# A change to a kernel

A Trainium2 kernel in raw Bass. Each change is traced through the code before it is run; then its result is given, and at the end why.

## The inputs

From the reference program:

~~~python
kernel_name = 'mk_metaformer_d2_conv_nchw128_r4_430bcb'
~~~

The reference program's inputs, by name, type and shape:

~~~text
x: float32 [8, 32, 16, 16]
L0_conv_freq_weights: float32 [32]
L0_conv_wq: float32 [32, 32]
L0_conv_bq: float32 [32]
L0_conv_wk: float32 [32, 32]
L0_conv_bk: float32 [32]
L0_conv_wv: float32 [32, 32]
L0_conv_bv: float32 [32]
L0_conv_wo: float32 [32, 32]
L0_conv_bo: float32 [32]
L0_ffn_ffn_w1: float32 [33, 19, 32, 128]
L0_ffn_ffn_b1: float32 [33, 19, 128]
L0_ffn_ffn_w2: float32 [33, 19, 128, 32]
L0_ffn_ffn_b2: float32 [33, 19, 32]
L0_ffn_wq: float32 [33, 19, 32, 32]
L0_ffn_wk: float32 [33, 19, 32, 32]
L0_ffn_wv: float32 [33, 19, 32, 32]
L0_ffn_wo: float32 [33, 19, 32, 32]
L0_ffn_attn_mask: bool [33, 19]
L0_ffn_ffn_mask: bool [33, 19]
L1_conv_w_off: float32 [54, 32, 3, 3]
L1_conv_b_off: float32 [54]
L1_conv_w: float32 [32, 32, 3, 3]
L1_conv_b: float32 [32]
L1_conv_gamma: float32 [32]
L1_conv_beta: float32 [32]
L1_ffn_gate_w: float32 [16, 32]
L1_ffn_gate_b: float32 [16]
L1_ffn_weight1: float32 [16, 33, 128]
L1_ffn_weight2: float32 [16, 129, 32]
~~~

## The kernel

This version passes the check below. Parts that the changes do not touch are left out, as marked.

~~~python
import concourse.bass as bass
from concourse import mybir
from contextlib import ExitStack
import numpy as np
B, C, H, W = 8, 32, 16, 16
N = H * W
P = 128
BP = P // C
J = B // BP
F = J * N
NH = N // P
STEPS, OPS = 33, 19
HID = 128
DG, K = 2, 3
TAPS = K * K
CG = C // DG
GK = DG * TAPS
# ... lines 18 to 26 stand in the diff
WINBANK = (5, 1)
WROWS = 8
SROWS = 4
NSTART = H + 1
MID = (SROWS - 1) / 2
SBLK = 2 * W
KBG = TAPS * BP * DG
# ... lines 34 to 41 stand in the diff
XROWS = SROWS + H + 4
K3 = 3
f32 = mybir.dt.float32
i32 = mybir.dt.int32
u32 = mybir.dt.uint32
ALU = mybir.AluOpType
ACT = mybir.ActivationFunctionType
AX = mybir.AxisListType
def constants():
# ... lines 51 to 53 left out
    cols["center"] = np.eye(P) - cols["mean"]
# ... lines 55 to 78 left out
def step_codes():
    return np.broadcast_to(4 * np.arange(STEPS)[None, :] - NONE, (OPS, STEPS)).astype(np.float32)
class Chain:
    def __init__(self, eng, sem):
        self.eng, self.sem, self.n = eng, sem, 0
# ... lines 84 to 87 left out
def metaformer_kernel(nc, a, out):
# ... lines 89 to 91 left out
    def sb(name, shape, dt=f32):
        return ctx.enter_context(nc.sbuf_tensor(name, shape, dt))
    sems = {}
    def sem(name):
        if name not in sems:
            sems[name] = ctx.enter_context(nc.semaphore(name))
        return sems[name]
    with ctx:
        cst = sb("cst", [P, NCST])
        NFIRST = CA["eps"][1]
        def const(name):
            return cst[:, CA[name][0]:CA[name][1]]
        ident, meanm, center, fold, ones, repl = (
            const(n) for n in ("ident", "mean", "center", "fold", "ones", "repl"))
        zero = cst[:, CA["base"][1] - 1:CA["base"][1]]
# ... lines 107 to 112 stand in the diff
        a4s = sb("a4s", [P, 4, C])
        a4t = sb("a4t", [P, 4, P])
        r4 = sb("r4", [P, 4, P])
        acol = sb("acol", [P, 4])
        bvrow = sb("bvrow", [P, C])
        q_sb = sb("q_sb", [P, F])
        k_sb = sb("k_sb", [P, F])
        v_sb = sb("v_sb", [P, J * NH, P])
        negmax = sb("negmax", [P, B, NH])
        att = sb("att", [P, F])
        masks = sb("masks", [OPS, 2, STEPS], i32)
        codes = sb("codes", [OPS, STEPS])
        table = sb("table", [OPS, 2, STEPS + TPAD])
        nexts_op = sb("nexts_op", [OPS, STEPS + 1], i32)
        nexts = sb("nexts", [1, OPS * (STEPS + 1)], i32)
        top = sb("top", [1, 8])
        topi = sb("topi", [1, 8], u32)
        rs4 = sb("rs4", [P, 4, C])
        w1 = sb("w1", [P, 2, HID])
        w2b1 = sb("w2b1", [HID, 2, C + 1])
        b2 = sb("b2", [P, 2])
# ... lines 134 to 142 left out
        xwin = sb("xwin", [P, J, XROWS, W])
# ... lines 144 to 158 left out
        probs = smatT[:, :, :, :, :].rearrange("p r k g n -> p (r k g n)")[:, 0:4 * F].rearrange(
            "p (r h m) -> p r h m", r=4, h=NH)
        probsT = early[:, 0:B * F].rearrange("p (r h m) -> p r h m", r=B, h=NH)
        relu = smatT[:, :, :, :, :].rearrange("p r k g n -> p (r k g n)")[:, 0:BP * F].rearrange(
# ... lines 163 to 166 left out
        bn = sb("bn", [P, 9])
# ... lines 168 to 179 left out
        rest = sb("rest", [P, N])
        pm = sb("pm", [P, N])
        pmT = sb("pmT", [P, NH, P])
        ut = sb("ut", [P, J * NH, P])
        pooled = sb("pooled", [P, E, BP, J])
        stacked = sb("stacked", [P, E // BP, BP, B])
        hid = sb("hid", [HID, E * B])
        eo = sb("eo", [P, BP, C])
        eoT = sb("eoT", [P, C])
# ... lines 189 to 195 stand in the diff
        for n in ATT:
            sem("r_" + n)
        loop_sems = range(sem(LOOP[0]).num, sem("r_" + ATT[-1]).num + 1)
        assert len(loop_sems) == len(LOOP) + len(ATT)
        for n in ("l_pick", "go_pe", "go_act", "go_sp", "clear_pe", "clear_act"):
            sem(n)
        load_sems = []
        for p in range(2):
            first = sem("l_w1_%d" % p).num
            sem("l_w2_%d" % p)
            sem("l_b2_%d" % p)
            load_sems.append(range(first, sem("l_attn_w_%d" % p).num + 1))
            assert len(load_sems[p]) == 4
        block = ctx.enter_context(nc.Block())
        def dr(name):
            return a[name]
        def every_pair(ap):
            return ap.unsqueeze(0).broadcast_to([BP, *ap.shape])
# ... lines 214 to 216 left out
        def att_pe(pe, px, weights, u_half=None, clock=None):
            S = lambda n: sem(px + n)
            wq_, wk_, wv_, wo_ = weights
            def project(bank, w, j):
                nc.tensor.matmul(ps[:, bank, 0:N], w, u[:, j * N:(j + 1) * N], start=True, stop=True).then_inc(S("proj"), 1)
            def scores(ts):
                for h in range(NH):
                    for t in ts:
                        j, bp = t // BP, t % BP
                        rows, q0 = slice(C * bp, C * bp + C), j * N + h * P
# ... lines 227 to 270 left out
            else:
                for bank, w in ((0, wq_), (2, wk_)):
                    nc.tensor.matmul(ps[:, bank, :], w, u[:, :], start=True, stop=True).then_inc(S("proj"), 1)
# ... lines 274 to 311 left out
        def att_act(act, px, bk):
# ... lines 313 to 330 left out
            def reciprocals(j):
                half = slice(j * N, j * N + N)
                act.wait_ge(S("su"), j + 1)
                total = ps[:, 4, 0:N] if j and px == "a_" else ps[:, 2, half]
                nc.scalar.activation(rstd[:, half], total, ACT.Ln).then_inc(S("ln"), 1)
                act.wait_ge(S("ln"), j + 1)
                nc.scalar.activation(rstd[:, half], rstd[:, half], ACT.Exp, scale=-1.0).then_inc(S("re"), 1)
# ... lines 338 to 348 left out
        def table_step(link, t):
            am, fm_ = masks[:, 0, :], masks[:, 1, :]
            t0, t1 = table[:, 0, :], table[:, 1, :]
            if t == 0:
                link.eng.wait_ge(sem("ld_m"), 48)
                link(nc.vector.memset(table[:, :, STEPS:], 0.0))
                link(nc.vector.tensor_tensor(t1[:, 0:STEPS], am, fm_, ALU.max))
                link(nc.vector.scalar_tensor_tensor(out=t0[:, 0:STEPS], in0=am, scalar=2.0, in1=codes[:, :],
                                                    op0=ALU.mult, op1=ALU.add))
            elif t == 1:
                link(nc.vector.tensor_tensor(t0[:, 0:STEPS], t0[:, 0:STEPS], fm_, ALU.add))
                link(nc.vector.tensor_tensor(t0[:, 0:STEPS], t0[:, 0:STEPS], t1[:, 0:STEPS], ALU.mult))
            elif t < 5:
                for n in (2 * (t - 2), 2 * (t - 2) + 1):
                    d, (src_, dst) = 1 << n, ((t0, t1) if n % 2 == 0 else (t1, t0))
                    link(nc.vector.tensor_tensor(dst[:, 0:STEPS], src_[:, 0:STEPS], src_[:, d:d + STEPS], ALU.min))
            elif t == 5:
                nc.vector.tensor_scalar(nexts_op[:, :], t0[:, 0:STEPS + 1], float(NONE), None,
                                        ALU.add).then_inc(sem("table_op"), 1)
        def att_dve(dve, px, bq, bv, between=None):
            S = lambda n: sem(px + n)
            def queries(j, count):
                half = slice(j * N, j * N + N)
                dve.wait_ge(S("proj"), count)
                nc.vector.tensor_scalar(q_sb[:, half], ps[:, 0, 0:N] if halves else ps[:, 0, half], bq, QSCALE,
                                        ALU.add, ALU.mult).then_inc(S("q"), 1)
# ... lines 375 to 382 left out
            def attended(j):
                half = slice(j * N, j * N + N)
                dve.wait_ge(S("av"), j + 1)
                dve.wait_ge(S("re"), j + 1)
                nc.vector.tensor_tensor(att[:, half], ps[:, 3 if j else 7, 0:N], rstd[:, half],
                                        ALU.mult).then_inc(S("att"), 1)
            halves = px == "a_"
            queries(0, 1)
            if between:
                between()
# ... lines 393 to 400 left out
            else:
                nc.vector.tensor_tensor(v_sb[:, :, :].rearrange("p i (g c) -> p (i g) c", c=C),
                                        ps[:, 7, :].rearrange("p (i c) -> p i c", c=C),
                                        bv.unsqueeze(1).broadcast_to([P, J * NH * BP, C]),
                                        ALU.add).then_inc(S("v"), 1)
# ... lines 406 to 411 left out
            attended(0)
            attended(1)
        def keep_clock(n, bank, weights=meanm, data=cst[:, 0:N]):
            for _ in range(n):
                nc.tensor.matmul(ps[:, bank, 0:N], weights, data, start=True, stop=True)
        def keep_long(n, bank):
            for _ in range(n):
                nc.tensor.matmul(ps[:, bank, :], meanm, cst[:, 0:2 * N], start=True, stop=True)
# ... lines 420 to 431 stand in the diff
                nc.tensor.matmul(ps[:, VBANK[j], 0:N], meanm, sq[:, j * N:(j + 1) * N],
                                 start=True, stop=True).then_inc(sem("norm_var"), 1)
            keep_clock(fills, bank)
        def norm_act(act, i, eps, shift=0.0):
            for j in range(J):
                act.wait_ge(sem("norm_c"), J * (i - 1) + j + 1)
                nc.scalar.activation(sq[:, j * N:(j + 1) * N], ps[:, CBANK[j], 0:N], ACT.Square, bias=shift).then_inc(sem("norm_sq"), 1)
            for j in range(J):
                half = slice(j * N, j * N + N)
                act.wait_ge(sem("norm_var"), J * (i - 1) + j + 1)
                nc.scalar.activation(rstd[:, half], ps[:, VBANK[j], 0:N], ACT.Ln, bias=eps).then_inc(sem("norm_ln"), 1)
                act.wait_ge(sem("norm_ln"), J * (i - 1) + j + 1)
                nc.scalar.activation(rstd[:, half], rstd[:, half], ACT.Exp, scale=-0.5).then_inc(sem("norm_rstd"), 1)
        def norm_dve(dve, i, j):
            dve.wait_ge(sem("norm_rstd"), J * (i - 1) + j + 1)
            return ps[:, CBANK[j], 0:N], rstd[:, j * N:(j + 1) * N]
        def recurrent(eng, body):
            cur = eng.alloc_register("cur")
            op = eng.alloc_register("op")
# ... lines 451 to 460 stand in the diff
                eng.reg_add(at, at, cur)
                ati = eng.snap(at, min_val=0, max_val=OPS * (STEPS + 1) - 1)
                eng.load(code, nexts[0:1, bass.ds(ati, 1)])
                eng.reg_alu(cur, code, 2, ALU.logical_shift_right)
# ... lines 465 to 504 stand in the diff
                    sem("l_w1_%d" % p), 16)
# ... lines 506 to 522 stand in the diff
                pe.sem_clear(sem("clear_pe"))
            def attention(self, pe, wi, p):
# ... lines 525 to 532 stand in the diff
                for g in range(BP):
                    rows = slice(C * g, C * g + C)
                    nc.tensor.matmul(ps[:, g, :], w1[rows, p, :], u[rows, :],
                                     start=True, stop=True).then_inc(sem("l_hid"), 1)
                pe.wait_ge(sem("l_w2_%d" % p), 16)
                pe.wait_ge(sem("l_b2_%d" % p), 16)
                pe.wait_ge(sem("l_rc"), 1)
                nc.tensor.matmul(ps[0:1, 5, 0:C], rcol[:, :], w2, start=True, stop=False)
                nc.tensor.matmul(ps[0:1, 5, 0:C], b2[0:C, p:p + 1], ident[0:C, 0:C],
                                 start=False, stop=True).then_inc(sem("l_col"), 1)
                for g in range(BP):
                    pe.wait_ge(sem("l_relu_dve" if g % 2 else "l_relu_act"), g // 2 + 1)
                    last = nc.tensor.matmul(ps[C * g:C * g + C, 4, :], w2, relu[:, g, :],
# ... lines 546 to 570 stand in the diff
                for g in (0, 2):
                    act.wait_ge(sem("l_hid"), g + 1)
# ... lines 573 to 590 stand in the diff
                for g in range(BP):
                    rows = slice(C * g, C * g + C)
                    last = nc.vector.tensor_copy(r4[rows, :, rows], rs4[rows, :, :])
                last.then_inc(sem("r_w"), 1)
                att_dve(dve, "r_", zero, None)
# ... lines 596 to 602 stand in the diff
                    nc.vector.tensor_scalar(relu[:, g, :], ps[:, g, :], w2b1[:, p, C:C + 1], 0.0,
                                            ALU.add, ALU.max).then_inc(sem("l_relu_dve"), 1)
# ... lines 605 to 641 stand in the diff
            link(nc.vector.max_index(topi[:, :], top[:, :], ps[0:1, 5, 0:OPS]))
            dve.sem_inc(sem("go_sp"), 1)
            dve.sem_inc(sem("go_pe"), 1)
            dve.sem_inc(sem("go_act"), 1)
        def by_fit(eng, fit_run, wide_run):
            eng.wait_ge(sem("c_fit"), 1)
            fits = eng.alloc_register("fits")
            eng.load(fits, fiti[0:1, 0:1])
            with eng.If_cmp(fits, 0, "IS_NE"):
                fit_run(eng)
            with eng.If_cmp(fits, 0, "IS_EQ"):
# ... lines 653 to 687 left out
        def relu_later(act, jh):
            act.wait_ge(sem("p_ax"), jh)
            nc.scalar.activation(tx[:, jh, :, :], tx[:, jh, :, :], ACT.Relu, bias=1.0, scale=-1.0).then_inc(sem("p_tx"), 1)
        def sigmoid_mask(dve, link, jh):
            dve.wait_ge(sem("c_me"), jh + 1)
            m = msk[:, jh, :]
            link(nc.vector.tensor_scalar(m, m, 1.0, None, ALU.add))
            link(nc.vector.reciprocal(m, m))
        def row_weights(dve, jh):
# ... lines 697 to 700 left out
            nc.vector.scalar_tensor_tensor(out=ty[:, jh, :, :], in0=disty[:, jh, :, :], scalar=-1.0 if jh else 1.0,
                                           in1=msk[:, jh, :].unsqueeze(2).broadcast_to([P, KBG, SROWS]),
                                           op0=ALU.mult, op1=ALU.mult).then_inc(sem("s_ty"), 1)
        def tent_y(act):
# ... lines 705 to 708 left out
            nc.scalar.activation(d, d, ACT.Relu, bias=1.0, scale=-1.0).then_inc(sem("s_ay"), 1)
# ... lines 710 to 712 left out
        def relu_x(act):
            act.wait_ge(sem("s_ax"), 1)
            nc.scalar.activation(tx[:, 0, :, :], distx[:, :, :], ACT.Relu, bias=1.0, scale=-1.0).then_inc(sem("s_tx"), 1)
        def window_transposes(jh, bank, part=range(12)):
            j, t0 = jh // NH, -SROWS if jh % NH == 0 else 5
            for i in part:
                t = t0 + i
                n = 2 * SROWS if t + SROWS < NSTART else SROWS
                rows = xwin[:, j, SROWS + t:SROWS + t + n, :].rearrange("p r c -> p (r c)")
                last = nc.tensor.transpose(ps[0:n * W, bank + i // 4, (i % 4) * P:(i % 4 + 1) * P], rows, ident)
            return last
        def keep_windows(copy, jh, bank, done):
            got = ps[:, bank:bank + 3, :].rearrange("p b (s x) -> p (b s) x", x=P)
            for g in range(DG):
                rows, chans = slice(64 * g, 64 * g + 64), slice(CG * g, CG * g + CG)
# ... lines 728 to 736 left out
        def step_weights(n, part=slice(0, K3)):
            jh, ki = n // K, n % K
            count = part.stop - part.start
            us = slice(BP * DG * (K * ki + part.start), BP * DG * (K * ki + part.stop))
            shape = [P, count * BP * DG, SROWS, W]
            return nc.vector.tensor_tensor(
                smat[:, n % 3, BP * part.start:BP * part.stop, :].rearrange("p u (g r c) -> p (u g) r c", g=DG, c=W),
                ty[:, jh, us, :].unsqueeze(3).broadcast_to(shape), tx[:, jh, us, :].unsqueeze(2).broadcast_to(shape),
                ALU.mult)
# ... lines 746 to 765 left out
        def fit_act(act):
# ... lines 767 to 772 left out
            for n in range(NSTEP):
# ... lines 774 to 777 left out
                bank = 3 * (n % 2)
                nc.scalar.activation(smatT[:, n % 2, :, :, :].rearrange("p k g n -> p (k g n)"),
                                     ps[:, bank:bank + 3, :].rearrange("p b n -> p (b n)"),
# ... lines 781 to 790 left out
        def fit_pe(pe):
            def transposes(n):
                bank = 3 * (n % 2)
# ... lines 794 to 797 left out
                for u in range(K * BP):
                    if n == 0 and u % BP == 0:
                        pe.wait_ge(sem("f_w0"), u // BP + 1)
                    last = nc.tensor.transpose(ps[:, bank + u // BP, (u % BP) * P:(u % BP + 1) * P],
                                               smat[:, n % 3, u, :], ident)
                last.then_inc(sem("f_tr"), 1)
            def products(n):
# ... lines 805 to 809 left out
                for blk in range(P // SBLK):
                    cols = slice(blk * SBLK, (blk + 1) * SBLK)
# ... lines 812 to 826 left out
            keep_clock(2, 0)
# ... lines 828 to 837 left out
        def wide_dve(dve):
# ... lines 839 to 845 left out
            for jh in range(J * NH):
                o = om[:, jh, 0, :].rearrange("p (k b g) -> p k b g", b=BP, g=DG)
                link(nc.vector.tensor_tensor(
                    o, o, const("widen").rearrange("p (k g) -> p k g", g=DG).unsqueeze(2).broadcast_to([P, TAPS, BP, DG]),
                    ALU.add))
# ... lines 851 to 855 left out
            for n, (jh, ki, g, w_) in enumerate(WIDE):
                if n % WJH == 0:
                    if jh:
                        sigmoid_mask(dve, link, jh)
                    for w in range(2):
# ... lines 861 to 866 left out
                        link(nc.vector.tensor_tensor(tyw[:, w, jh, :, :], distw[:, w, :, :],
                                                     msk[:, jh, :].unsqueeze(2).broadcast_to(shape), ALU.mult))
# ... lines 869 to 872 left out
                us = slice(K * BP * ki, K * BP * (ki + 1))
# ... lines 874 to 876 left out
                nc.vector.tensor_tensor(smat[:, n % 3, :, :].rearrange("p u (r c) -> p u r c", c=W),
                                        rows.unsqueeze(3).broadcast_to(shape), colw.unsqueeze(2).broadcast_to(shape),
                                        ALU.mult).then_inc(sem("w_w"), 1)
# ... lines 880 to 882 left out
        def wide_act(act):
# ... lines 884 to 893 left out
            for n, (jh, ki, g, w_) in enumerate(WIDE):
                if n % WJH == 0:
                    for w in range(2):
# ... lines 897 to 900 left out
                        nc.scalar.activation(d, d, ACT.Relu, bias=1.0, scale=-1.0).then_inc(sem("w_ay"), 1)
# ... lines 902 to 907 left out
        def wide_pe(pe):
            pe.wait_ge(sem("f_xta"), DG * (J * NH - 1))
            for j in range(J):
                for w in range(2):
                    last = nc.tensor.transpose(
                        ps[:, 2 + j, w * P:(w + 1) * P],
                        xwin[:, j, XTOP + WROWS * w:XTOP + WROWS * w + WROWS, :].rearrange("p r c -> p (r c)"), ident)
# ... lines 915 to 949 left out
        def _(sp):
            for j in range(J):
                sp.dma_start(x[:, j * N:(j + 1) * N], dr("x")[:, j * N:(j + 1) * N]).then_inc(sem("ld_x%d" % j), 16)
            sp.dma_start(a4[:, :, :], every_pair(dr("L0_conv_w4"))).then_inc(sem("ld_a"), 16)
            sp.dma_start(acol[:, :], every_pair(dr("L0_conv_col"))).then_inc(sem("ld_a"), 16)
            sp.dma_start(bvrow[:, :], dr("L0_conv_bv").partition_broadcast(P)).then_inc(sem("ld_a"), 16)
            sp.dma_start(masks[:, 0, :], dr("L0_ffn_attn_mask")).then_inc(sem("ld_m"), 16)
            sp.dma_start(masks[:, 1, :], dr("L0_ffn_ffn_mask")).then_inc(sem("ld_m"), 16)
            sp.dma_start(codes[:, :], dr("codes")).then_inc(sem("ld_m"), 16)
            sp.wait_ge(sem("table_op"), 1)
            sp.dma_start(nexts[0:1, :].rearrange("a (o s) -> a o s", o=OPS), nexts_op[:, :]).then_inc(sem("table"), 16)
            sp.wait_ge(sem("table"), 16)
            recurrent(sp, SPBody())
            for j in range(J):
                half = slice(j * N, j * N + N)
                sp.wait_ge(sem("out_ready"), j + 1)
                sp.dma_start(out[:, half], fin[:, half]).then_inc(sem("stored"), 16)
            sp.wait_ge(sem("stored"), 16 * J)
        @block.gpsimd
        def _(pool):
# ... lines 970 to 974 left out
            pool.dma_start(woff_n[:, :], dr("L1_conv_w_off").rearrange("o c a b -> o (c a b)")).then_inc(sem("ld_c"), 16)
            pool.dma_start(wc_n[:, :], dr("L1_conv_w").rearrange("o c a b -> o (c a b)")).then_inc(sem("ld_c"), 16)
            pool.dma_start(gw_n[:, :], dr("L1_ffn_gate_w")).then_inc(sem("ld_c"), 16)
            pool.dma_start(boff[:, :], dr("L1_conv_b_off").partition_broadcast(P)).then_inc(sem("ld_c"), 16)
            pool.dma_start(ccol[:, :], every_pair(dr("L1_conv_col"))).then_inc(sem("ld_d"), 16)
            pool.dma_start(gb[:, :], dr("L1_ffn_gate_b").rearrange("(e k) -> e k", k=1).unsqueeze(1).broadcast_to(
                [E, B, 1])).then_inc(sem("ld_d"), 16)
            w1_ = dr("L1_ffn_weight1").rearrange("(q g) d h -> g d q h", g=BP)
            for g in range(BP):
                pool.dma_start(ew1[C * g:C * g + C, :, :], w1_[g, 0:C, :, :]).then_inc(sem("ld_d"), 16)
            pool.dma_start(eb1[:, :], dr("L1_ffn_weight1")[:, C, :]).then_inc(sem("ld_d"), 16)
            w2_ = dr("L1_ffn_weight2").rearrange("e h o -> h e o")
            pool.dma_start(ew2[:, :, :], w2_[0:HID, :, :]).then_inc(sem("ld_d"), 16)
            pool.dma_start(eb2[:, :], dr("L1_ffn_weight2")[:, HID, :]).then_inc(sem("ld_d"), 16)
            pool.wait_ge(sem("b_u"), 3)
            nc.gpsimd.memset(xwin[:, :, 0:XTOP, :], 0.0).then_inc(sem("zero_x"), 1)
            nc.gpsimd.memset(xwin[:, :, XTOP + H:, :], 0.0).then_inc(sem("zero_x"), 1)
            nc.gpsimd.memset(xt[:, :, :, :, :], 0.0).then_inc(sem("zero_x"), 1)
            for g in range(DG):
                other = slice(CG * (1 - g), CG * (1 - g) + CG)
                nc.gpsimd.memset(xtw[:, :, g, :, :, other], 0.0).then_inc(sem("zero_x"), 1)
            tents_pool(pool)
        @block.scalar
        def _(act):
            act.dma_start(cst[:, 0:NFIRST], dr("cst")[:, 0:NFIRST]).then_inc(sem("ld_norm"), 16)
            act.dma_start(cst[:, NFIRST:], dr("cst")[:, NFIRST:]).then_inc(sem("ld_cst"), 16)
# ... lines 1001 to 1008 left out
            for g in range(BP):
                rows = slice(C * g, C * g + C)
# ... lines 1011 to 1020 left out
            def exp_mask(jh):
                act.wait_ge(sem("c_oms"), jh + 1)
                nc.scalar.activation(msk[:, jh, :], om[:, jh, 2, :], ACT.Exp, scale=-1.0).then_inc(sem("c_me"), 1)
# ... lines 1024 to 1040 left out
            link(nc.scalar.activation(bn[:, 2:3], ps[:, 1, 0:1], ACT.Ln, bias=eps5))
            nc.scalar.activation(bn[:, 3:4], bn[:, 2:3], ACT.Exp, scale=-0.5).then_inc(sem("c_rs"), 1)
            act.wait_ge(sem("c_stat"), 4)
            norm_act(act, 4, eps5, bn[:, 8:9])
# ... lines 1045 to 1052 left out
        def _(pe):
            pe.wait_ge(sem("warm"), 1)
            keep_clock(3, 5, sq[:, 0:P], sq[:, 0:N])
            pe.wait_ge(sem("ld_norm"), 16)
            norm_pe(pe, 1, lambda j: (sem("ld_x%d" % j), 16), 2)
# ... lines 1058 to 1062 left out
                    nc.tensor.transpose(ps[0:C, 2, tap * OCH:(tap + 1) * OCH].rearrange("c (t k g) -> c t g k", t=3, g=DG),
                                        woff_n[:, tap::TAPS], ident[0:OCH, 0:OCH])
                for tap in range(TAPS):
                    nc.tensor.transpose(ps[0:C, 3, tap * C:(tap + 1) * C], wc_n[:, tap::TAPS], ident[0:C, 0:C])
                nc.tensor.transpose(ps[0:C, 4, 0:E], gw_n[:, :], ident[0:E, 0:E]).then_inc(sem("c_w"), 1)
            att_pe(pe, "a_", [a4t[:, n, :] for n in range(4)], "a_u", keep_clock)
            norm_pe(pe, 2, lambda j: (sem("a_x"), j + 1), 2)
            pe.wait_ge(sem("b_u"), 1)
            nc.tensor.matmul(ps[0:1, 5, 0:C], u[0:C, 0:1], ident[0:C, 0:C], start=True, stop=True).then_inc(sem("b_col"), 1)
# ... lines 1072 to 1080 stand in the diff
                ki, kj = tap // K, tap % K
                to, frm, n = max(0, 1 - kj), max(0, kj - 1), W - abs(kj - 1)
                for bp in range(BP):
                    rows = slice(C * bp, C * bp + C)
                    for j in range(J):
                        o = ps[OPAD * j:OPAD * j + OPAD, bp, 0:N].rearrange("o (r c) -> o r c", c=W)
                        last = nc.tensor.matmul(o[:, :, to:to + n], woff[rows, tap, :],
                                                xwin[rows, j, XTOP - 1 + ki:XTOP - 1 + ki + H, frm:frm + n],
# ... lines 1089 to 1106 left out
            keep_clock(2, 4)
            pe.wait_ge(sem("f_xtd"), DG)
            window_transposes(3, WINBANK[1]).then_inc(sem("c_xt"), 1)
            keep_clock(4, 4)
            def to_end():
                keep_clock(4, 4)
# ... lines 1113 to 1115 left out
                nc.tensor.matmul(ps[:, 1, 0:1], fold, bn[:, 1:2], start=True, stop=True).then_inc(sem("c_fold"), 1)
                keep_clock(5, 4)
                def shift():
                    pe.wait_ge(sem("c_stat"), 3)
                    nc.tensor.matmul(ps[:, 5, 0:1], center, bn[:, 7:8], start=True, stop=True).then_inc(sem("c_fold"), 1)
                norm_pe(pe, 4, lambda j: (sem("c_xn"), j + 1), 2, 4, shift)
# ... lines 1122 to 1138 left out
                keep_clock(2, 4)
# ... lines 1140 to 1143 left out
                keep_clock(1, 4)
# ... lines 1145 to 1151 left out
                keep_clock(1, 1)
# ... lines 1153 to 1167 left out
                keep_clock(1, 1)
# ... lines 1169 to 1180 left out
        def _(dve):
            nc.vector.memset(sq[:, 0:N], 0.0).then_inc(sem("warm"), 1)
            link = Chain(dve, sem("d_main"))
            def weights_of_1():
# ... lines 1185 to 1188 left out
                for g in range(BP):
                    rows = slice(C * g, C * g + C)
# ... lines 1191 to 1193 left out
            for j in range(J):
                centered, scale = norm_dve(dve, 1, j)
                nc.vector.scalar_tensor_tensor(out=u[:, j * N:(j + 1) * N], in0=centered, scalar=acol[:, 0:1], in1=scale,
                                               op0=ALU.mult, op1=ALU.mult).then_inc(sem("a_u"), 1)
# ... lines 1198 to 1202 left out
            for j in range(J):
                half = slice(j * N, j * N + N)
                dve.wait_ge(sem("a_wo"), j + 1)
                nc.vector.scalar_tensor_tensor(out=x[:, half], in0=ps[:, j, 0:N], scalar=acol[:, 3:4], in1=x[:, half],
                                               op0=ALU.add, op1=ALU.add).then_inc(sem("a_x"), 1)
            centered, scale = norm_dve(dve, 2, 0)
            for cols in (FIRST, REST):
                nc.vector.tensor_tensor(u[:, cols], centered[:, cols], scale[:, cols], ALU.mult).then_inc(sem("b_u"), 1)
            dve.wait_ge(sem("b_col"), 1)
# ... lines 1212 to 1219 stand in the diff
                for j in range(J):
                    last = nc.vector.tensor_copy(gwt[C * g:C * g + C, j, :, g, j], ps[0:C, 4, 0:E])
            last.then_inc(sem("c_wd"), 1)
            nc.vector.tensor_copy(ebcol[:, :].rearrange("p (e b) -> p e b", b=B),
# ... lines 1224 to 1230 stand in the diff
            for bp in (1, 3):
                dve.wait_ge(sem("c_omc"), bp + 1)
                nc.vector.tensor_copy(omc[:, bp, :], ps[:, bp, 0:N]).then_inc(sem("c_omd"), 1)
            def offsets(jh):
                j, h = jh // NH, jh % NH
                dve.wait_ge(sem("c_om"), h + 1)
                got = ps[:, OMBANK[h], :].rearrange("p (b j o) -> p b j o", b=BP, j=J)[:, :, j, :]
                nc.vector.tensor_tensor(om[:, jh, :, :].rearrange("p t (k b g) -> p b (t k) g", b=BP, g=DG),
                                        got[:, :, 0:OCH].rearrange("p b (x g) -> p b x g", g=DG),
                                        offb[:, :].rearrange("p (x g) -> p x g", g=DG).unsqueeze(1).broadcast_to(
                                            [P, BP, OCH // DG, DG]),
                                        ALU.add).then_inc(sem("c_oms"), 1)
# ... lines 1243 to 1257 left out
            first_weights(slice(0, 1))
# ... lines 1259 to 1261 left out
            first_weights(slice(1, 2))
            first_weights(slice(2, K3))
# ... lines 1264 to 1266 left out
            link(nc.vector.bn_stats(stats[:, :], ps[:, 7, :]))
            nc.vector.bn_aggr(agg[:, :], stats[:, :]).then_inc(sem("c_stat"), 1)
            dve.wait_ge(sem("c_fold"), 1)
            link(nc.vector.tensor_tensor(bn[:, 0:1], agg[:, 0:1], ps[:, 0, 0:1], ALU.subtract))
            nc.vector.scalar_tensor_tensor(out=bn[:, 1:2], in0=bn[:, 0:1], scalar=bn[:, 0:1], in1=agg[:, 1:2],
                                           op0=ALU.mult, op1=ALU.add).then_inc(sem("c_stat"), 1)
            link(nc.vector.tensor_tensor(bn[:, 5:6], ps[:, 0, 0:1], ccol[:, 0:1], ALU.add))
            link(nc.vector.tensor_tensor(bn[:, 6:7], ccol[:, 0:1], bn[:, 5:6], ALU.subtract))
            dve.wait_ge(sem("c_rs"), 1)
# ... lines 1276 to 1282 stand in the diff
                                           op0=ALU.mult, op1=ALU.add).then_inc(sem("c_stat"), 1)
            scaled(1)
            dve.wait_ge(sem("c_fold"), 3)
            nc.vector.tensor_copy(bn[:, 8:9], ps[:, 5, 0:1]).then_inc(sem("c_stat"), 1)
            dve.wait_ge(sem("c_stat"), 4)
            for j in range(J):
                centered, scale = norm_dve(dve, 4, j)
                nc.vector.scalar_tensor_tensor(out=u[:, j * N:(j + 1) * N], in0=centered, scalar=bn[:, 8:9], in1=scale,
                                               op0=ALU.add, op1=ALU.mult).then_inc(sem("e_u"), 1)
            dve.wait_ge(sem("e_lg"), 1)
            link(nc.vector.max(ltop[:, :], ps[:, 0, 0:N]))
            link(nc.vector.tensor_scalar(lnm[:, 0:1], ltop[:, 0:1], gb[:, 0:1], -1.0, ALU.add, ALU.mult))
            nc.vector.tensor_tensor(lnm[:, 1:2], lnm[:, 0:1], gb[:, 0:1], ALU.add).then_inc(sem("e_max"), 1)
# ... lines 1296 to 1299 left out
            nc.vector.scalar_tensor_tensor(out=pm[:, :], in0=pr[:, :], scalar=lnm[:, 3:4], in1=mask[:, :],
                                           op0=ALU.mult, op1=ALU.mult).then_inc(sem("e_pm"), 1)
# ... lines 1302 to 1305 left out
            for j in range(J):
                last = nc.vector.tensor_tensor(pooled[:, :, :, j], both[:, j, :, :, j],
                                               const("ownc").unsqueeze(1).broadcast_to([P, E, BP]), ALU.mult)
            last.then_inc(sem("e_in"), 1)
            dve.wait_ge(sem("e_sel"), 3)
            nc.vector.tensor_tensor(stacked[:, :, :, :].rearrange("p q g b -> p q g b"),
                                    ps[:, 5, 0:E * B].rearrange("p (q g b) -> p q g b", g=BP, b=B),
                                    const("ownc").unsqueeze(1).unsqueeze(3).broadcast_to([P, E // BP, BP, B]),
                                    ALU.mult).then_inc(sem("e_in"), 1)
            dve.wait_ge(sem("e_mlp"), 2)
            link(nc.vector.tensor_tensor(eo[:, :, :], ps[:, 7, 0:BP * C].rearrange("p (g o) -> p g o", g=BP),
                                         const("owne").unsqueeze(2).broadcast_to([P, BP, C]), ALU.mult))
            link(nc.vector.tensor_reduce(eoT[:, :], eo[:, :, :].rearrange("p g o -> p o g"), AX.X, ALU.add))
            for j in range(J):
                nc.vector.tensor_tensor(eol[:, j, :, :], eoT[:, :].unsqueeze(1).broadcast_to([P, BP, C]),
                                        const("own")[:, j * BP:(j + 1) * BP].unsqueeze(2).broadcast_to([P, BP, C]),
                                        ALU.mult).then_inc(sem("e_ol"), 1)
            for j in range(J):
                half = slice(j * N, j * N + N)
                dve.wait_ge(sem("e_y"), j + 1)
                nc.vector.scalar_tensor_tensor(out=fin[:, half], in0=ps[:, 2 + j, 0:N], scalar=bn[:, 7:8], in1=x[:, half],
                                               op0=ALU.add, op1=ALU.add).then_inc(sem("out_ready"), 1)
def pair_major(v):
    return np.asarray(v).reshape(BP, J, C, N).transpose(0, 2, 1, 3).reshape(P, F)
def kernel(**inputs):
# ... lines 1331 to 1341 left out
    inputs["L0_ffn_w4"] = np.concatenate([inputs.pop("L0_ffn_" + n) for n in ("wq", "wk", "wv", "wo")], -1)
    b1 = np.asarray(inputs.pop("L0_ffn_ffn_b1"))
    inputs["L0_ffn_ffn_w2b1"] = np.concatenate([inputs.pop("L0_ffn_ffn_w2"), b1[..., None]], -1)
    for name, v in inputs.items():
# ... lines 1346 to 1348 left out
        elif name in ("L0_ffn_w4", "L0_ffn_ffn_w1", "L0_ffn_ffn_w2b1", "L0_ffn_ffn_b2"):
# ... lines 1350 to 1352 left out
    out = nc.dram_tensor("out", (P, F), f32, kind="ExternalOutput").ap()
    metaformer_kernel(nc, aps, out)
    res = _run(nc, [arrays], core_ids=[0]).results[0]["out"]
    return np.ascontiguousarray(res.reshape(BP, C, J, H, W).transpose(0, 2, 1, 3, 4)).reshape(B, C, H, W)
~~~

## The check

Each version is built for the chip and then run in the instruction-level simulator with its race detector on. The run must end, and the outputs must be finite and agree with the reference within bounds. A version can fail by a data race, a semaphore race, a deadlock, NaN or inf, wrong values, a read of memory that it has not written, or a refusal by the build. The simulator fills memory that was never written with NaN and refuses most reads of bytes that still belong to an earlier tile.

## Change 1, to the kernel above

~~~diff
--- before.py
+++ after.py
@@ -18,9 +18,9 @@
 OCH = 3 * GK
 E, TOPK = 16, 8
 QSCALE = float(C) ** -0.5
-NEST = (3, 3, 2)
-assert 2 * NEST[0] * NEST[1] * NEST[2] >= STEPS
-NONE = 4 * STEPS
+ROUNDS = (STEPS + 1) // 2
+NONE = 256
+assert NONE >= 4 * STEPS
 TPAD = 32
 TAKEN = -3e38
 OMBANK = (4, 0)
@@ -34,8 +34,7 @@
 ACT_COPIES = (1, 2, 6)
 CBANK, VBANK = (6, 7), (0, 1)
 FIRST, REST = slice(0, 1), slice(1, N)
-FILL = (0, 1)
-LONG = 3
+LONG = 1
 OPAD = 64
 CENTER = TAPS // 2
 XTOP = SROWS + 2
@@ -107,6 +106,7 @@
         eps6, eps5 = cst[:, CA["eps"][0]:CA["eps"][0] + 1], cst[:, CA["eps"][0] + 1:CA["eps"][1]]
         x = sb("x", [P, F])
         u = sb("u", [P, F])
+        xs = sb("xs", [P, F])
         sq = sb("sq", [P, F])
         rstd = sb("rstd", [P, F])
         a4 = sb("a4", [P, 4, C])
@@ -189,7 +189,7 @@
         eol = sb("eol", [P, J, BP, C])
         fin = sb("fin", [P, F])
         ps = ctx.enter_context(nc.psum_tensor("ps", [P, 8, 512], f32))
-        LOOP = ["l_col", "l_done", "l_hc", "l_rc", "l_hid", "l_relu_act", "l_relu_dve", "l_ffn", "l_h"]
+        LOOP = ["l_col", "l_done", "l_hc", "l_rc", "l_hid", "l_relu_act", "l_relu_dve", "l_ffn", "l_h", "l_xs"]
         ATT = ["w", "proj", "q", "k", "v", "sc", "mx", "ex", "pt", "pta", "ptd", "su", "ln", "re", "av", "att", "wo", "fin"]
         for n in LOOP:
             sem(n)
@@ -420,12 +420,12 @@
         def keep_warm(n, bank):
             for _ in range(n):
                 nc.tensor.matmul(ps[0:C, bank, 0:2 * C], meanm[:, 0:C], cst[:, 0:2 * C], start=True, stop=True)
-        def norm_pe(pe, i, ready, fills, bank=5, between=None):
+        def norm_pe(pe, i, ready, fills, bank=5, between=None, src=x):
             for j in range(J):
                 if j and between:
                     between()
                 pe.wait_ge(*ready(j))
-                nc.tensor.matmul(ps[:, CBANK[j], 0:N], center, x[:, j * N:(j + 1) * N],
+                nc.tensor.matmul(ps[:, CBANK[j], 0:N], center, src[:, j * N:(j + 1) * N],
                                  start=True, stop=True).then_inc(sem("norm_c"), 1)
             for j in range(J):
                 pe.wait_ge(sem("norm_sq"), J * (i - 1) + j + 1)
@@ -451,10 +451,10 @@
             code = eng.alloc_register("code")
             at = eng.alloc_register("at")
             wi = eng.alloc_register("wi")
-            live = eng.alloc_register("live")
+            stride = eng.alloc_register("stride")
             has_att = eng.alloc_register("has_att")
             has_ffn = eng.alloc_register("has_ffn")
-            def fetch():
+            def fetch(p):
                 body.start(eng)
                 eng.load(op, topi[0:1, 0:1])
                 eng.reg_mul(at, op, STEPS + 1)
@@ -465,40 +465,33 @@
                 if body.loads:
                     eng.reg_mul(wi, cur, OPS)
                     eng.reg_add(wi, wi, op)
+                    eng.reg_alu(wi, wi, STEPS * OPS - 1, ALU.min)
+                    body.load(eng, wi, p)
                 eng.reg_add(cur, cur, 1)
             eng.reg_mov(cur, 0)
-            eng.reg_mov(live, 1)
-            fetch()
-            with eng.Fori(0, NEST[0]), eng.If_cmp(live, 1, "IS_EQ"), \
-                    eng.Fori(0, NEST[1]), eng.If_cmp(live, 1, "IS_EQ"), eng.Fori(0, NEST[2]):
+            eng.reg_mov(stride, 1)
+            fetch(0)
+            with eng.Fori(0, ROUNDS, stride):
                 for p in range(2):
-                    with eng.If_cmp(live, 1, "IS_EQ"):
-                        with eng.If_cmp(code, NONE, "IS_LT"):
-                            body.begin(eng)
-                            eng.reg_alu(has_ffn, code, 1, ALU.bitwise_and)
-                            eng.reg_alu(has_att, code, 2, ALU.bitwise_and)
-                            with eng.If_cmp(has_att, 0, "IS_NE"):
-                                body.attention(eng, wi, p)
-                            with eng.If_cmp(has_ffn, 0, "IS_NE"):
-                                body.ffn(eng, wi, p, fetch)
-                            with eng.If_cmp(has_ffn, 0, "IS_EQ"):
-                                body.no_ffn(eng, p, fetch)
-                        with eng.If_cmp(code, NONE, "IS_GE"):
-                            body.finish(eng)
-                            eng.reg_mov(live, 0)
+                    with eng.If_cmp(code, NONE, "IS_LT"):
+                        body.begin(eng, p)
+                        eng.reg_alu(has_ffn, code, 1, ALU.bitwise_and)
+                        eng.reg_alu(has_att, code, 2, ALU.bitwise_and)
+                        with eng.If_cmp(has_att, 0, "IS_NE"):
+                            body.attention(eng, wi, p)
+                        with eng.If_cmp(has_ffn, 0, "IS_NE"):
+                            body.ffn(eng, p, fetch)
+                        with eng.If_cmp(has_ffn, 0, "IS_EQ"):
+                            body.no_ffn(eng, p, fetch)
+                eng.reg_alu(stride, code, 8, ALU.logical_shift_right)
+                eng.reg_mul(stride, stride, ROUNDS)
+                eng.reg_add(stride, stride, 1)
         class SPBody:
             loads = True
             def start(self, sp):
                 sp.wait_ge(sem("go_sp"), 1)
                 sp.sem_clear(sem("go_sp"))
-            def begin(self, sp):
-                pass
-            def attention(self, sp, wi, p):
-                i = sp.snap(wi, min_val=0, max_val=STEPS * OPS - 1)
-                w4 = dr("L0_ffn_w4")[bass.ds(i, 1), :, :].rearrange("o c d -> (o c) d")
-                sp.dma_start(rs4[:, :, :].rearrange("p a c -> p (a c)"), every_pair(w4)).then_inc(
-                    sem("l_attn_w_%d" % p), 16)
-            def ffn(self, sp, wi, p, fetch):
+            def load(self, sp, wi, p):
                 i = sp.snap(wi, min_val=0, max_val=STEPS * OPS - 1)
                 step = lambda name: dr("L0_ffn_ffn_" + name)[bass.ds(i, 1)]
                 sp.dma_start(w1[:, p, :], every_pair(step("w1").rearrange("o c d -> (o c) d"))).then_inc(
@@ -506,17 +499,23 @@
                 sp.dma_start(w2b1[:, p, :], step("w2b1").rearrange("o c d -> (o c) d")).then_inc(sem("l_w2_%d" % p), 16)
                 sp.dma_start(b2[:, p:p + 1], every_pair(step("b2").rearrange("o (c k) -> (o c) k", k=1))).then_inc(
                     sem("l_b2_%d" % p), 16)
-                fetch()
+            def begin(self, sp, p):
+                pass
+            def attention(self, sp, wi, p):
+                i = sp.snap(wi, min_val=0, max_val=STEPS * OPS - 1)
+                w4 = dr("L0_ffn_w4")[bass.ds(i, 1), :, :].rearrange("o c d -> (o c) d")
+                sp.dma_start(rs4[:, :, :].rearrange("p a c -> p (a c)"), every_pair(w4)).then_inc(
+                    sem("l_attn_w_%d" % p), 16)
+            def ffn(self, sp, p, fetch):
+                fetch(1 - p)
             def no_ffn(self, sp, p, fetch):
-                fetch()
-            def finish(self, sp):
-                pass
+                fetch(1 - p)
         class PEBody:
             loads = False
             def start(self, pe):
                 pe.wait_ge(sem("go_pe"), 1)
                 pe.sem_clear(sem("go_pe"))
-            def begin(self, pe):
+            def begin(self, pe, p):
                 pe.wait_ge(sem("c_wa"), 2 * BP)
                 pe.wait_ge(sem("c_wd"), 1)
                 pe.wait_ge(sem("clear_pe"), 1)
@@ -525,8 +524,7 @@
                 pe.wait_ge(sem("r_w"), 1)
                 att_pe(pe, "r_", [r4[:, n, :] for n in range(4)])
                 pe.wait_ge(sem("r_fin"), 1)
-            def ffn(self, pe, wi, p, fetch):
-                keep_clock(FILL[p], 7)
+            def ffn(self, pe, p, fetch):
                 w2 = w2b1[:, p, 0:C]
                 pe.wait_ge(sem("l_w1_%d" % p), 16)
                 nc.tensor.matmul(ps[:, 6, 0:1], w1[0:C, p, :], u[0:C, 0:1], start=True, stop=True).then_inc(sem("l_hc"), 1)
@@ -546,25 +544,22 @@
                                             start=True, stop=True)
                 last.then_inc(sem("l_ffn"), 1)
                 keep_long(LONG, 7)
-                fetch()
+                fetch(1 - p)
             def no_ffn(self, pe, p, fetch):
                 nc.tensor.matmul(ps[0:1, 5, 0:C], u[0:C, 0:1], ident[0:C, 0:C],
                                  start=True, stop=True).then_inc(sem("l_col"), 1)
-                fetch()
-            def finish(self, pe):
-                norm_pe(pe, 3, lambda j: (sem("b_x"), j + 1), 0)
-                keep_long(LONG + 1, 5)
+                fetch(1 - p)
         class ACTBody:
             loads = False
             def start(self, act):
                 act.wait_ge(sem("go_act"), 1)
                 act.sem_clear(sem("go_act"))
-            def begin(self, act):
+            def begin(self, act, p):
                 act.wait_ge(sem("clear_act"), 1)
                 act.sem_clear(sem("clear_act"))
             def attention(self, act, wi, p):
                 att_act(act, "r_", 0.0)
-            def ffn(self, act, wi, p, fetch):
+            def ffn(self, act, p, fetch):
                 act.wait_ge(sem("l_w2_%d" % p), 16)
                 act.wait_ge(sem("l_hc"), 1)
                 nc.scalar.activation(rcol[:, :], ps[:, 6, 0:1], ACT.Relu, bias=w2b1[:, p, C:C + 1]).then_inc(sem("l_rc"), 1)
@@ -573,18 +568,20 @@
                     nc.scalar.activation(relu[:, g, :], ps[:, g, :], ACT.Relu,
                                          bias=w2b1[:, p, C:C + 1]).then_inc(sem("l_relu_act"), 1)
                 act.sem_inc(sem("l_done"), 1)
-                fetch()
+                fetch(1 - p)
             def no_ffn(self, act, p, fetch):
                 act.sem_inc(sem("l_done"), 1)
-                fetch()
-            def finish(self, act):
-                pass
+                fetch(1 - p)
         class DVEBody:
             loads = False
             def start(self, dve):
                 pass
-            def begin(self, dve):
-                pass
+            def begin(self, dve, p):
+                dve.wait_ge(sem("l_xs"), J)
+                dve.sem_clear(loop_sems)
+                dve.sem_clear(load_sems[1 - p])
+                dve.sem_inc(sem("clear_pe"), 1)
+                dve.sem_inc(sem("clear_act"), 1)
             def attention(self, dve, wi, p):
                 dve.wait_ge(sem("l_attn_w_%d" % p), 16)
                 dve.wait_ge(sem("zero_r4"), 1)
@@ -596,7 +593,7 @@
                 dve.wait_ge(sem("r_wo"), J)
                 nc.vector.tensor_copy(u[:, :].rearrange("p (j n) -> p j n", j=J), ps[:, 0:J, 0:N]).then_inc(sem("r_fin"), 1)
                 dve.wait_ge(sem("r_fin"), 1)
-            def ffn(self, dve, wi, p, fetch):
+            def ffn(self, dve, p, fetch):
                 dve.wait_ge(sem("l_w2_%d" % p), 16)
                 def hidden(g):
                     dve.wait_ge(sem("l_hid"), g + 1)
@@ -605,37 +602,31 @@
                 hidden(1)
                 self.pick(dve)
                 hidden(3)
-                fetch()
+                fetch(1 - p)
                 dve.wait_ge(sem("l_b2_%d" % p), 16)
                 dve.wait_ge(sem("l_ffn"), 1)
+                for j in range(J):
+                    half = slice(j * N, j * N + N)
+                    nc.vector.scalar_tensor_tensor(out=xs[:, half], in0=ps[:, 4, half], scalar=b2[:, p:p + 1],
+                                                   in1=x[:, half], op0=ALU.add, op1=ALU.add).then_inc(sem("l_xs"), 1)
                 nc.vector.tensor_scalar(u[:, :], ps[:, 4, :], b2[:, p:p + 1], None, ALU.add).then_inc(sem("l_h"), 1)
                 dve.wait_ge(sem("l_h"), 1)
-                self.end(dve, p)
+                dve.wait_ge(sem("l_done"), 1)
             def no_ffn(self, dve, p, fetch):
                 self.pick(dve)
-                fetch()
-                self.end(dve, p)
+                fetch(1 - p)
+                summed()
+                for name in ("w1", "w2", "b2"):
+                    dve.wait_ge(sem("l_%s_%d" % (name, p)), 16)
+                dve.wait_ge(sem("l_done"), 1)
             def pick(self, dve):
                 dve.wait_ge(sem("l_col"), 1)
                 pick_op(dve, "l_pick")
                 dve.sem_clear(sem("l_pick"))
-            def end(self, dve, p):
-                dve.wait_ge(sem("l_done"), 1)
-                dve.sem_clear(loop_sems)
-                dve.sem_clear(load_sems[p])
-                dve.sem_inc(sem("clear_pe"), 1)
-                dve.sem_inc(sem("clear_act"), 1)
-            def finish(self, dve):
-                for j in range(J):
-                    half = slice(j * N, j * N + N)
-                    nc.vector.tensor_tensor(x[:, half], x[:, half], u[:, half], ALU.add).then_inc(sem("b_x"), 1)
-                dve.wait_ge(sem("zero_x"), 5)
-                for j in range(J):
-                    centered, scale = norm_dve(dve, 3, j)
-                    nc.vector.scalar_tensor_tensor(out=xwin[:, j, XTOP:XTOP + H, :],
-                                                   in0=centered.rearrange("p (r c) -> p r c", r=H), scalar=0.0,
-                                                   in1=scale.rearrange("p (r c) -> p r c", r=H),
-                                                   op0=ALU.max, op1=ALU.mult).then_inc(sem("c_u"), 1)
+        def summed():
+            for j in range(J):
+                half = slice(j * N, j * N + N)
+                nc.vector.tensor_tensor(xs[:, half], x[:, half], u[:, half], ALU.add).then_inc(sem("l_xs"), 1)
         def pick_op(dve, name):
             link = Chain(dve, sem(name))
             link(nc.vector.max(top[:, :], ps[0:1, 5, 0:OPS]))
@@ -1072,9 +1063,11 @@
             weights_of_3()
             pe.wait_ge(sem("b_u"), 3)
             pe.wait_ge(sem("table"), 16)
-            keep_warm(18, 7)
-            keep_long(LONG, 7)
+            keep_warm(14, 7)
+            keep_long(3, 7)
             recurrent(pe, PEBody())
+            norm_pe(pe, 3, lambda j: (sem("l_xs"), j + 1), 0, src=xs)
+            keep_long(2, 5)
             pe.wait_ge(sem("c_wd"), 1)
             pe.wait_ge(sem("c_u"), J)
             for tap in (CENTER, *range(CENTER), *range(CENTER + 1, TAPS)):
@@ -1212,8 +1205,6 @@
             pick_op(dve, "d_pick")
             centered, scale = norm_dve(dve, 2, 1)
             nc.vector.tensor_tensor(u[:, N:], centered, scale, ALU.mult).then_inc(sem("b_u"), 1)
-            dve.sem_inc(sem("clear_pe"), 1)
-            dve.sem_inc(sem("clear_act"), 1)
             dve.wait_ge(sem("zero_c"), 3)
             dve.wait_ge(sem("c_w"), 1)
             for g in range(BP):
@@ -1224,7 +1215,16 @@
                                   ident[0:E, 0:E].unsqueeze(2).broadcast_to([E, E, B])).then_inc(sem("c_wd"), 1)
             dve.wait_ge(sem("ld_c"), 64)
             dve.wait_ge(sem("table"), 16)
+            dve.wait_ge(sem("b_u"), 3)
+            summed()
             recurrent(dve, DVEBody())
+            dve.wait_ge(sem("zero_x"), 5)
+            for j in range(J):
+                centered, scale = norm_dve(dve, 3, j)
+                nc.vector.scalar_tensor_tensor(out=xwin[:, j, XTOP:XTOP + H, :],
+                                               in0=centered.rearrange("p (r c) -> p r c", r=H), scalar=0.0,
+                                               in1=scale.rearrange("p (r c) -> p r c", r=H),
+                                               op0=ALU.max, op1=ALU.mult).then_inc(sem("c_u"), 1)
             link(nc.vector.tensor_tensor(offb[:, :].rearrange("p (t k g) -> p t k g", t=3, g=DG),
                                          boff[:, :].rearrange("p (t g k) -> p t k g", t=3, g=DG),
                                          const("base").rearrange("p (t k g) -> p t k g", t=3, g=DG), ALU.add))
@@ -1276,7 +1276,7 @@
             link(nc.vector.tensor_tensor(bn[:, 4:5], bn[:, 3:4], ccol[:, 1:2], ALU.mult))
             def scaled(j):
                 half = slice(j * N, j * N + N)
-                nc.vector.scalar_tensor_tensor(out=x[:, half], in0=ps[:, 7, half], scalar=bn[:, 4:5], in1=x[:, half],
+                nc.vector.scalar_tensor_tensor(out=x[:, half], in0=ps[:, 7, half], scalar=bn[:, 4:5], in1=xs[:, half],
                                                op0=ALU.mult, op1=ALU.add).then_inc(sem("c_xn"), 1)
             scaled(0)
             nc.vector.scalar_tensor_tensor(out=bn[:, 7:8], in0=bn[:, 6:7], scalar=bn[:, 4:5], in1=ccol[:, 2:3],
~~~

### Trace

Step 1. The hunks in order.
- Constants: `NEST` becomes `ROUNDS` = 17, `NONE` goes from 132 to 256, `FILL` goes, `LONG` becomes 1.
- New SBUF buffer `xs`, [128, 512] fp32, 2 KiB per partition.
- New semaphore `l_xs`, last in `LOOP`, so inside `loop_sems`.
- `norm_pe` takes `src`.
- `recurrent`: one `Fori(0, ROUNDS, stride)` with a register stride; `fetch(p)` clamps `wi` and calls `body.load`.
- SP: the w1, w2b1 and b2 loads move from `ffn` into `load`; `finish` disappears.
- PE: norm 3 moves after the loop and reads `xs`; the fills change.
- ACT: signatures only.
- DVE: clears move from `end` to `begin`, with `load_sems[1 - p]`; `xs` is written every step; `summed` is new.
- PE main: `keep_warm(14, 7)`, `keep_long(3, 7)`, norm 3, `keep_long(2, 5)`.
- DVE main: the initial `clear_*` increments go; `summed()` comes before the loop, xwin writes after it.
- `scaled` reads `xs`.

Step 2. Table values. `step_codes` gives 4s - 256. With masks the largest is 128 + 3 - 256 = -125, still negative, so the min chain picks the earliest active step and 0 means none. Adding 256 gives a code of 0 to 131, or exactly 256. The last shift is 32, reading columns up to 65 = STEPS + TPAD. The fp32 values are exact. `assert NONE >= 4 * STEPS` is 256 >= 132.

Step 3. Does the loop stop, and at the right place? While code < 256, `code >> 8` is 0 and stride is 0 * 17 + 1 = 1. For code 256 it is 18, so from any index the next value is at least 18, past 17. Trip 0 runs p=0 and p=1. If the fetch at p=0 returns 256, the p=1 `IS_LT` block is skipped. With all 33 steps live, trip 16 runs step 32 at p=0; the fetch then uses cur = 33, `at` at most 18*34+33 = 645 = OPS*(STEPS+1)-1, column 33 is the zero pad, and the code is 256. Thirty-four slots suffice. Whether `Fori` takes a register step and rereads it is builder behaviour not printed; that stays an open risk.

Step 4. Index of the speculative load. On code 256, cur is 64 and wi = 64*19 + op, at least 1216. `eng.reg_alu(wi, wi, STEPS * OPS - 1, ALU.min)` makes it 626, inside the snap bound. A legal source row is read and no step uses the result.

Step 5. Can the early load overwrite live weights? In step n, parity p, SP waits for `go_sp`, then writes w1, w2b1 and b2 at 1-p. Their last readers are in step n-1. The PE reads of w1 precede `l_hid`, which the relu engines wait on. The ACT and DVE relus precede PE's last matmul and `l_ffn`, which DVE waits on. DVE's own b2 reads end in `l_h` (waited) and `l_xs` (waited in `begin`). PE's b2 read precedes `l_col`. `go_sp` follows all of these. An attention-only step waits for its three unused loads by the `for name in ("w1", "w2", "b2")` loop, so the write-after-write is ordered too.

Step 6. Are the load-semaphore clears ordered? `begin` at parity p clears `load_sems[1 - p]`, the set of step n-1. In an ffn step, DVE waited on w2 and b2 itself; PE waited on w1, w2 and b2 before `l_ffn`; ACT waited on w2 before `l_done`. `l_attn_w` was waited on by DVE whenever it was issued. The next loads on that set need this step's `go_sp`, after the clear. At the first step set 1 is untouched, while SP's `fetch(0)` load raises set 0, which is not cleared. The full 16 is always awaited, as the Trainium skill's "DMA: Bandwidth & Descriptors" demands. Each set has one load in flight per semaphore.

Step 7. Loop semaphores. `begin` waits `l_xs` >= 2, then clears. First trip: `summed()` gives 2. Each ffn gives 2 from two `scalar_tensor_tensor` instructions; each no_ffn gives 2 by `summed()`. Could ACT or PE still be waiting on a cleared name? ACT raises `l_done` after its waits; its activations' increments were consumed by PE before `l_ffn`. In no_ffn, PE passes `r_fin` before issuing `l_col`, which DVE awaited. None is left waiting.

Step 8. The handshakes `clear_pe` and `clear_act`: one increment per live `begin`, consumed once by each engine's `begin`. The dropped initial increments match the dropped trailing ones. A second increment would need DVE through the step, hence PE's `l_col` and ACT's `l_done`, both after their clears. On the last fetch no `begin` runs on any engine, so counts balance. `go_act` is cleared by ACT after `l_done`. Its next raise needs `l_col`, which needs ACT's `l_rc`, or ACT's attention work. For SP the next raise is held by DVE's waits on loads that SP issues after clearing `go_sp`.

Step 9. PE's new post-loop wait `(sem("l_xs"), j + 1)`. Could an earlier step's increments satisfy it? In the last step DVE cleared `l_xs` before raising `clear_pe`, and PE waited on that, so PE sees only the last step's two increments. No later clear exists. The two DVE writers raise in order, half 0 then half 1.

Step 10. PSUM banks of norm 3, now possibly overlapping DVE's tail. "PSUM — Partial Sum Buffer" makes any two engines in one bank and quadrant a collision. DVE's `tensor_scalar` still reads bank 4; norm 3 writes 6, 7, 0, 1 and then 5. Bank 6's last reader is ACT's rcol, ended by `l_rc`, which PE awaited. Banks 0 to 3 were read by the relus, awaited by PE. Bank 5 was read by the pick, and `go_pe` follows its linked instructions. After attention only, banks 0 and 1 are released by `r_fin`, and bank 7's v and attended reads came before `wo`. Bank 4 is not written before PE's `c_u` wait, which DVE raises after `l_h`.

Step 11. Values. ffn gives xs = (ps4 + b2) + x, while u = ps4 + b2: the old final sum. In an attention-only step u is ready by the awaited `r_fin`. x stays unchanged in the loop. `scaled` writes x = ps7 * bn4 + xs, which equals the old x update; norm 4 uses the default `src=x` after `c_xn`, and `fin` reads that x. The operands are one PSUM tensor, one SBUF tensor and a [P, 1] scalar, which is legal.

Step 12. Visibility of xs for `scaled`: DVE waits `norm_rstd` for both halves in norm 3, which descends from PE's waits on both `l_xs` increments. The xwin writes keep `zero_x` >= 5. No printed line waits on the removed `b_x`. ACT's post-loop norm 3 lies in left-out lines; its old `finish` was empty, so its call did not move.

Step 13. `u` reuse: `summed()` reads u, and the next write to u follows `begin`'s `l_xs` wait. The initial one waits `b_u` >= 3. `assert len(loop_sems) == len(LOOP) + len(ATT)` still counts 28 contiguous names. The final speculative load is never awaited, but nothing printed touches its bytes later.

Step 14. Weighing. No fault is found. The riskiest access is norm 3's PE read of `xs` with its writes to banks 6 and 7 while DVE finishes the step; it is closed by the `l_xs` clear before `clear_pe` and by bank 4 being left alone. The residual risks are the register stride in `Fori` and left-out aliases. The forecast is a pass.

Verdict before the run: it passes the check (chance of passing: 80 in 100).

### Result

The version failed with a semaphore race.

~~~text
SemaphoreRace: The program ends on core 0 but no engine of the core is ordered after these semaphore increments. Wait for each on core 0 before the program ends (a plain Pool drain also waits for Pool's own DMAs):
  semaphore $134 l_w1_0: SP (I-236) (incremented it to 16)
  semaphore $136 l_b2_0: SP (I-246) (incremented it to 16)
~~~

## Trying a fix

The message says that the program ends with no engine ordered after SP's increments of $134 `l_w1_0` (I-236) and $136 `l_b2_0` (I-246). Step 13 noticed the unawaited load but weighed only its bytes. The line `body.load(eng, wi, p)` runs in every `fetch`, also when `code` is 256. The `code < NONE` block, which holds all printed waits on these loads, is then skipped, and the final set is neither awaited nor cleared. The set 0 names point to a `fetch(0)`, either the opening one or one after a p=1 step. A repair must leave no load whose semaphore increment no engine is ordered after before the program ends. Guarding the load in `fetch` covers both parities and all three loads; a wait after the loop would have to know the parity.

~~~diff
--- before.py
+++ after.py
@@ -467,5 +467,6 @@
                     eng.reg_add(wi, wi, op)
                     eng.reg_alu(wi, wi, STEPS * OPS - 1, ALU.min)
-                    body.load(eng, wi, p)
+                    with eng.If_cmp(code, NONE, "IS_LT"):
+                        body.load(eng, wi, p)
                 eng.reg_add(cur, cur, 1)
             eng.reg_mov(cur, 0)
~~~

With code 256, SP now issues no weight load, so neither semaphore set keeps an unordered increment. Every live code still loads early, and its step waits: PE, ACT and DVE in `ffn`, DVE in `no_ffn`. No count changes, since a live step has its three loads as before. The new risk is one more nested `If_cmp` around a `snap`, a form the original loop already used. Wrong values hidden by the first message remain possible but unlikely. Chance of passing: 88 in 100.

The patched version passed the check.

The pass confirms that the terminating fetch's loads were the fault. The patch cures it: no weight load is issued at code 256, and the order between live steps is unchanged. It gives up the branch-free prefetch, since SP now tests `code` at each fetch. The clamp with `STEPS * OPS - 1` has become superfluous and could go. The message names two of the three loads of the set. Why `l_w2_0` is absent is not shown by the printed text; the guard removes its surplus load too. The sentence that a wait after the loop would have to know the parity is too strong. After at least one live step both sets stand at 16 or are on the way there, so waits on both would do; only with no live step is set 1 never raised, and such waits would hang. The patched version was not run on a chip.

## Why change 1 failed

The rule comes from the message: at least one engine must be ordered after each DMA's semaphore increment before the program ends. The first kernel issued these loads only in a live ffn step, where PE waits for all three at 16, so none could be left over. The output does not read the surplus bytes. What a late increment would do on a chip, or to a following kernel, was not run.

The trace in hindsight. Step 13 reached the fault and dismissed it: "The final speculative load is never awaited, but nothing printed touches its bytes later." It assumed that an unread destination makes an unawaited DMA harmless, and left the semaphore at the program's end out. Step 4 closed likewise, with "no step uses the result". Step 6's "The full 16 is always awaited" is false for that load and contradicts step 13. SP's tail does not cover it either: it ends at `sp.wait_ge(sem("stored"), 16 * J)` and waits for no weight load.

Step 2's live codes should run from 1 to 131, since an active step has at least one mask bit. Step 3's open doubt whether `Fori` takes a register step is answered for the simulator: the patched version keeps it and passes; whether the step is reread the pass does not show, since with a step of 1 the rounds after code 256 only skip their blocks.

To carry over. When a change prefetches loads before the test that ends a loop, follow the last, unused load's semaphore to the end of the program and find at least one engine that is ordered after its increments; an unread destination does not excuse a missing order.
